# A change to a kernel

A Trainium2 kernel in raw Bass. Each change is traced through the code before it is run; then its result is given, and at the end why.

## The inputs

From the reference program:

~~~python
kernel_name = 'mk_audio_tower_d2_tok_audfeat512_r4_ba1c73'
~~~

The reference program's inputs, by name, type and shape:

~~~text
x: float32 [32, 750, 64]
L0_tok_W: float32 [1024, 128]
L0_tok_b: float32 [128]
L0_tok_gamma: float32 [128]
L0_tok_beta: float32 [128]
L0_attn_A_log: float32 [128, 16]
L0_attn_ln_gamma: float32 [128]
L0_attn_ln_beta: float32 [128]
L0_attn_delta_W: float32 [128, 1]
L0_attn_delta_b: float32 [1]
L0_attn_B_W: float32 [128, 2048]
L0_attn_B_b: float32 [2048]
L0_attn_C_W: float32 [128, 2048]
L0_attn_C_b: float32 [2048]
L0_attn_D_W: float32 [128, 128]
L0_attn_D_b: float32 [128]
L0_attn_D_scale: float32 [128]
L0_attn_key_W: float32 [128, 64]
L0_attn_key_b: float32 [64]
L0_attn_recall_W: float32 [64, 128]
L0_attn_recall_b: float32 [128]
L0_attn_gate_W: float32 [128, 1]
L0_attn_gate_b: float32 [1]
L0_attn_M: float32 [64, 64]
L0_ffn_w_gating: float32 [128, 6]
L0_ffn_gamma: float32 [128]
L0_ffn_w1: float32 [6, 128, 512]
L0_ffn_w2: float32 [6, 512, 128]
L1_attn_qkv_w: float32 [384, 128]
L1_attn_qkv_b: float32 [384]
L1_attn_rpb: float32 [16, 13]
L1_attn_proj_w: float32 [128, 128]
L1_attn_proj_b: float32 [128]
L1_ffn_router_w: float32 [11, 128]
L1_ffn_W1: float32 [6, 128, 341]
L1_ffn_b1: float32 [6, 341]
L1_ffn_W2: float32 [6, 341, 128]
L1_ffn_b2: float32 [6, 128]
~~~

## The kernel

This version passes the check below. Parts that the changes do not touch are left out, as marked.

~~~python
from contextlib import ExitStack
import concourse.bass as bass
from concourse import mybir
def audio_tower(nc, t, out):
    f32 = mybir.dt.float32
    f32r = mybir.dt.float32r
    ALU = mybir.AluOpType
    ACT = mybir.ActivationFunctionType
    AX = mybir.AxisListType.X
    B, L, D = out.shape
    CB = 4
    NCH = B // CB
    NP = NCH // 2
    CT = CB * L
    TOK = B * L
    G = L + 1
    NS = 16
    NE = 6
    HID = 512
    HT = HID // D
    FF = 341
    FT = 3
    FR = FF - 2 * D
    K = 7
    HEADS = 16
    OH = K * HEADS
    NPART = 11
    TS = 128
    NTILE = (TOK + NE * (TS - 1)) // TS
    NTILE += NTILE % 2
    NTHR = -(-TOK // TS)
    SCALE = float(D // HEADS) ** -0.5
    EPS = 1e-5
    SEG = [(s, min(512, TOK - s)) for s in range(0, TOK, 512)]
    NSEG = len(SEG)
# ... lines 36 to 43 left out
    with ctx:
        def sb(name, shape, dt=f32):
            return ctx.enter_context(nc.sbuf_tensor("s_" + name, shape, dt))
        def sem(name):
            return ctx.enter_context(nc.semaphore(name))
        xfm = sb("xfm", [128, TOK])
        xnfm = sb("xnfm", [128, TOK])
        H = sb("H", [L, B, D])
# ... lines 52 to 57 left out
        MR = sb("MR", [64, 128])
# ... lines 59 to 75 left out
        R_COLS = 10 * TOK + 1
        R = sb("R", [128, R_COLS])
        psum = ctx.enter_context(nc.psum_tensor("psum", [128, 8, 512], f32))
        x_sorted = nc.dram_tensor("x_sorted", (NTILE * TS, D), f32, kind="Internal").ap()
        y_sorted = nc.dram_tensor("y_sorted", (NTILE * TS, D), f32, kind="Internal").ap()
        taken = [0]
        def fresh():
            taken[0] = 0
        def take(*shape, parts=128):
            n = 1
            for s in shape:
                n *= s
            view = R[0:parts, taken[0]:taken[0] + n]
            taken[0] += n
            assert taken[0] <= R_COLS
            if len(shape) > 1:
                ax = "abcd"[:len(shape)]
                view = view.rearrange("p (" + " ".join(ax) + ") -> p " + " ".join(ax),
                                      **{x: s for x, s in zip(ax, shape)})
            return view
        def bank(b, parts=128, n=CT):
            return psum[0:parts, b, 0:n]
        def bank_tm(b):
            return psum[0:L, b, 0:CB * D].rearrange("p (j d) -> p j d", j=CB)
# ... lines 100 to 106 left out
        N_PREP = 11 * 16
        def wait_apart(eng, s, value):
            eng.wait_ge(s, value)
            eng.sem_inc(apart, 1)
        class Tally:
            def __init__(self, eng, s):
                self.eng, self.sem, self.base, self.n = eng, s, 0, 0
            def add(self, ins):
                self.n += 1
                return ins.then_inc(self.sem, 1)
            def wait(self, apart=False):
                (wait_apart(self.eng, self.sem, self.base + self.n) if apart
                 else self.eng.wait_ge(self.sem, self.base + self.n))
            def loop(self, trips, per):
                start = self.base + self.n
                with self.eng.Fori(0, trips) as i:
                    self.base, self.n = start + i * per, 0
                    yield i
                    assert self.n == per, (self.n, per)
                self.base, self.n = start + trips * per, 0
        def stage_end(eng, k):
            eng.drain().then_inc(stage_done, 1)
            eng.wait_ge(stage_done, 4 * k)
        def fm(tile, c):
            return tile[:, bass.ds(c * CT, CT)]
        def col(name, k=0):
            return cols[:, at[name] + k:at[name] + k + 1]
        class Norm:
            def __init__(self, tag, n):
                self.n = n
                self.var_ready = sem(tag + "_var_ready")
                self.rstd_ready = sem(tag + "_rstd_ready")
                self.xs_ready = sem(tag + "_xs_ready")
                self.xT_ready = sem(tag + "_xT_ready")
                self.xT_free = sem(tag + "_xT_free")
        def norm_stats(dve, nm, step, src, u):
            for j in range(CB):
                step.add(dve.bn_stats(stat[:, u, j, :], src[:, j, :]))
            step.wait(True)
            for j in range(CB):
                ins = dve.bn_aggr(mv[:, u, j, :], stat[:, u, j, :])
            ins.then_inc(nm.var_ready, 1)
        def norm_pool(pool, nm, step, u, ready, two):
            step.add(pool.tensor_scalar(pa[:, u, :], mv[:, u, :, 1], 1.0, EPS, ALU.mult, ALU.add))
            step.wait()
            last = pool.tensor_tensor(rstd[:, u, :], pa[:, u, :], mhalf[:, :], ALU.pow)
            if two:
                step.add(last)
                step.wait()
                step.add(pool.tensor_tensor(pa[:, u, :], rstd[:, u, :], rstd[:, u, :], ALU.mult))
                step.wait()
                step.add(pool.tensor_tensor(pa[:, u, :], pa[:, u, :], mv[:, u, :, 1], ALU.mult))
                step.wait(True)
                step.add(pool.tensor_scalar(pa[:, u, :], pa[:, u, :], 1.0, EPS, ALU.mult, ALU.add))
                step.wait()
                step.add(pool.tensor_tensor(pa[:, u, :], pa[:, u, :], mhalf[:, :], ALU.pow))
                step.wait()
                last = pool.tensor_tensor(rstd2[:, u, :], pa[:, u, :], rstd[:, u, :], ALU.mult)
            last.then_inc(ready, 1)
        def norm_apply(dve, nm, u, c, keep=None):
            dve.wait_ge(nm.xT_ready, nm.n * (c + 1))
            for w, r in ((0, rstd), (1, rstd2))[:2 if keep is not None else nm.n]:
                for j in range(CB):
                    dst = xs[:, u, w, j, :]
                    if w and keep is not None:
                        dst = keep[:, bass.ds(c * CB + j, 1), :].rearrange("p a d -> p (a d)")
                    ins = dve.tensor_scalar(dst, H[:, bass.ds(c * CB + j, 1), :].rearrange("p a d -> p (a d)"),
                                            mv[:, u, j, 0:1], r[:, u, j:j + 1], ALU.subtract, ALU.mult)
            ins.then_inc(nm.xs_ready, 1)
        def norm_transposes(pe, nm, u, c, banks):
            pe.wait_ge(nm.xs_ready, c + 1)
            for w in range(nm.n):
                pe.wait_ge(nm.xT_free, nm.n * c + w + 1)
                b = banks[w if nm.n == 2 else u]
                for j in range(CB):
                    ins = pe.transpose(psum[:, b, j * L:(j + 1) * L], xs[:, u, w, j, :], ident[0:L, 0:L])
                ins.then_inc(nm.xT_ready, 1)
        def norm_copies(act, nm, u, c, banks, scale=None, bias=None, dst=xfm):
            for w in range(nm.n):
                wait_apart(act, nm.xT_ready, 2 * nm.n + nm.n * c + w + 1)
                b = banks[w if nm.n == 2 else u]
                if w == 0:
                    ins = act.activation(fm(dst, c), bank(b), ACT.Copy)
                else:
                    ins = act.activation(fm(xnfm, c), bank(b), ACT.Identity, scale=scale,
                                         bias=0.0 if bias is None else bias)
                ins.then_inc(nm.xT_free, 1)
# ... lines 194 to 235 left out
        Y = take(TOK)
# ... lines 237 to 256 left out
        prio = sb("prio", [128, 16])
# ... lines 258 to 261 left out
        before = take(L, parts=L)
# ... lines 263 to 276 left out
        XN = take(B, D, parts=L)
# ... lines 278 to 297 left out
        OG = take(B, D, parts=L)
# ... lines 299 to 301 left out
        w_proj = take(D)
        sel = take(K, OH)
        spread = take(K, D, parts=OH)
        rpb_w = take(OH, parts=K)
        posc = take(CT, parts=K)
        qkv = take(2, 3, CT)
        prod = take(2, K, CT)
        S_fm = take(2, CT, parts=OH)
        P_tm = take(2, CB, OH, parts=L)
        P_fm = take(2, CT, parts=OH)
        pv = take(2, CT)
        pv_t = take(2, CT)
        mx = take(2, CB, HEADS, parts=L)
# ... lines 315 to 317 left out
        nE = Norm("e", 1)
        wE_ready = sem("wE_ready")
        qkv_mm, qkv_ready = sem("qkv_mm"), sem("qkv_ready")
        prod_r, S_mm, S_ready = sem("at_prod"), sem("S_mm"), sem("S_ready")
        ST_ready, sub_done, exp_done, P_ready = sem("ST_ready"), sem("sub_done"), sem("exp_done"), sem("P_ready")
        PT_ready, P_fm_ready = sem("PT_ready"), sem("P_fm_ready")
        pb_mm, pb_free, pv_ready = sem("pb_mm"), sem("pb_free"), sem("pv_ready")
        proj_mm = sem("proj_mm")
        v1 = take(NE, FF)
        v2 = take(NE, 2, D)
        v2b = take(NE, D, parts=FR)
        b1b = take(NE, parts=FR)
        b2 = take(D, parts=NE)
        pw = take(NE, parts=NPART)
        pwb = take(NE, D, parts=NPART)
        fh = take(3, FT, CT)
        facc = take(CT)
        fo = take(2, CB, D, parts=L)
        srep = take(CB)
        z = take(8, 16, parts=CB)
        zs = take(8, parts=CB)
        wcT = take(CB, parts=NPART)
        ew = take(NE, CB)
        ewT = take(CB, parts=NE)
        bb = take(CB)
        assert taken[0] <= R_COLS - B * D
        nF = Norm("f", 1)
        wF_ready = sem("wF_ready")
        srep_ready, lgt_mm, rt_max, rt_exp = sem("srep_ready"), sem("lgt_mm"), sem("rt_max"), sem("rt_exp")
        wc_dve, wcT_mm, wcT_ready = sem("wc_dve"), sem("wcT_mm"), sem("wcT_ready")
        ew_mm, ewT_ready, bb_mm = sem("ew_mm"), sem("ewT_ready"), sem("bb_mm")
        f_mm, f_free = sem("f_mm"), sem("f_free")
        fo_mm, fo_free = sem("fo_mm"), sem("fo_free")
        facc_ready, fT_ready, out_ready = sem("facc_ready"), sem("fT_ready"), sem("out_ready")
        out_done = [sem("out_done0"), sem("out_done1")]
        FFN = ([(1, e, j) for e in (0, 1, 2) for j in range(FT)]
               + [(2, e, j) for e in (0, 1) for j in range(FT)]
               + [(1, 3, j) for j in range(FT)] + [(2, 2, j) for j in range(FT)]
               + [(1, 4, j) for j in range(FT)] + [(2, 3, j) for j in range(FT)]
               + [(1, 5, j) for j in range(FT)] + [(2, e, j) for e in (4, 5) for j in range(FT)])
        NF = len(FFN)
        block = ctx.enter_context(nc.Block())
        @block.sync
        def _(sp):
            sp.dma_start(w_emb, t["w_emb"]).then_inc(wload, 16)
            sp.dma_start(cols[:, :], t["cols"]).then_inc(wload, 16)
            sp.dma_start(ident[:, :], t["ident"]).then_inc(wload, 16)
            sp.dma_start(rows[:, :, :], t["rows"]).then_inc(wload, 16)
            sp.dma_start(wprep[:, 0:3, :], t["w_full"]).then_inc(wload, 16)
            sp.dma_start(wprep[0:64, 3, :], t["key_WT"]).then_inc(wload, 16)
            sp.dma_start(wprep[0:64, 4, 0:64], t["M_T"]).then_inc(wload, 16)
            sp.dma_start(wprep[0:64, 5, :], t["recall_W"]).then_inc(wload, 16)
            sp.dma_start(keyb[:, :], t["key_b"]).then_inc(wload, 16)
            sp.dma_start(smallw[:, 0:NE + NPART], t["smallw"]).then_inc(wload, 16)
            sp.dma_start(prio[:, :], t["prio"]).then_inc(wload, 16)
            with sp.Fori(0, NP) as i:
                for u in range(2):
                    sp.wait_ge(y_mm, i * 2 + u + 1)
                    sp.dma_start(xg[:, u], t["xg"][bass.ds(i * 2 + u, 1)].rearrange("a p j n -> (a p) j n"))\
                        .then_inc(xg_ready[u], 16)
            with sp.Fori(0, NS // 2) as i:
                for u in range(2):
                    sp.wait_ge(w_split, i * 2 + u + 1)
                    sp.dma_start(wBC[:, u], t["wBC"][bass.ds(i * 2 + u, 1)].rearrange("a p w d -> (a p) w d"))\
                        .then_inc(wBC_ready[u], 16)
            sp.wait_ge(stage_done, 4 * 3)
            sp.dma_start(w1, t["w1"]).then_inc(w12_ready, 16)
            sp.dma_start(w2, t["w2"]).then_inc(w12_ready, 16)
            for dst, name in ((before, "before"), (thr, "thr"), (tile_no, "tile_no"), (rest, "rest")):
                sp.dma_start(dst, t[name]).then_inc(w12_ready, 16)
            sp.wait_ge(scat_done, 16 * B)
            with sp.Fori(0, NTILE // 2) as i:
                for u in range(2):
                    sp.wait_ge(xT_mm, i * 2 + u + 1)
                    sp.dma_start(xt[:, u], x_sorted[bass.ds((i * 2 + u) * TS, TS)]).then_inc(xt_ready[u], 16)
            sp.wait_ge(stage_done, 4 * 5)
            for dst, name in ((w_qkv, "w_qkv"), (w_proj, "w_proj"), (sel, "sel"), (spread, "spread"),
                              (rpb_w, "rpb_w"), (posc, "posc")):
                sp.dma_start(dst, t[name]).then_inc(wE_ready, 16)
            for dst, name in ((v1, "v1"), (v2, "v2"), (v2b, "v2b"), (b1b, "b1b"), (b2, "b2"), (pw, "pw"),
                              (pwb, "pwb")):
                sp.dma_start(dst, t[name]).then_inc(wF_ready, 16)
            with sp.Fori(0, NP) as i:
                for u in range(2):
                    sp.wait_ge(out_ready, i * 2 + u + 1)
                    sp.dma_start(out[bass.ds((i * 2 + u) * CB, CB)].rearrange("b l d -> l b d"), fo[:, u])\
                        .then_inc(out_done[u], 16)
            for u in range(2):
                sp.wait_ge(out_done[u], 16 * (NP + 1))
        @block.gpsimd
        def _(pool):
# ... lines 409 to 415 left out
            for i in step.loop(NP, 2 * 1 + 2 * 6):
# ... lines 417 to 419 left out
                for u in range(2):
                    wait_apart(pool, nA.var_ready, i * 2 + u + 1)
                    norm_pool(pool, nA, step, u, nA.rstd_ready, True)
            pool.wait_ge(fill_done, 16)
# ... lines 424 to 440 left out
            for i in step.loop(NP, 2 * 6):
                for u in range(2):
                    wait_apart(pool, nC.var_ready, i * 2 + u + 1)
                    norm_pool(pool, nC, step, u, nC.rstd_ready, True)
            stage_end(pool, 4)
# ... lines 446 to 456 left out
            for c in range(NCH + 1):
# ... lines 458 to 462 left out
                                                bass.IndirectOffsetOnAxis(ap=slot[:, b:b + 1], axis=0))\
                            .then_inc(og_ready[c % 2], 16)
                if c:
                    pool.wait_ge(nE.var_ready, c)
                    norm_pool(pool, nE, step, (c - 1) % 2, nE.rstd_ready, False)
            stage_end(pool, 6)
            for i in step.loop(NP, 2):
                for u in range(2):
                    wait_apart(pool, nF.var_ready, i * 2 + u + 1)
                    norm_pool(pool, nF, step, u, nF.rstd_ready, False)
            stage_end(pool, 7)
        @block.scalar
        def _(act):
            act.wait_ge(wload, N_PREP)
            act.activation(A_pos[:, :], cols[:, at["A_log"]:at["A_log"] + NS], ACT.Exp).then_inc(prep_act, 1)
            act.sem_inc(y_fm_ready, 2)
            act.sem_inc(nA.xT_free, 2)
            act.sem_inc(C_ready, 2)
            def bias_copy(i):
                for u in range(2):
                    act.wait_ge(y_mm, i * 2 + u + 3)
                    act.wait_ge(yT_ready, i * 2 + u + 1)
                    act.activation(y_fm[:, u], bank(u), ACT.Identity, bias=col("tok_b"), scale=1.0)\
                        .then_inc(y_fm_ready, 1)
# ... lines 487 to 493 left out
            stage_end(act, 1)
            act.wait_ge(delta_act, NCH)
            act.activation(dl[:, 1:1 + TOK], dl[:, 1:1 + TOK], ACT.Exp).then_inc(delta_act, 1)
            act.wait_ge(delta_act, NCH + 1)
            act.activation(dl[:, 1:1 + TOK], dl[:, 1:1 + TOK], ACT.Ln, bias=1.0, scale=1.0).then_inc(delta_act, 1)
            stage_end(act, 2)
            act.sem_inc(bc_free, 2)
            def decays(i):
                for u in range(2):
                    n = i * 2 + u
                    wait_apart(act, th_free, n + 1)
                    act.activation(th[:, u], dl[:, 1:1 + TOK], ACT.Tanh, scale=A_half[:, bass.ds(n, 1)])\
                        .then_inc(th_ready, 1)
                    wait_apart(act, ea_free, n + 1)
                    act.activation(ea, dl[:, 1:1 + TOK], ACT.Exp, scale=A_neg[:, bass.ds(n, 1)])\
                        .then_inc(ea_ready, 1)
                    wait_apart(act, ra_free, n + 1)
                    act.activation(ra[:, u], dl[:, 0:TOK], ACT.Exp, scale=A_pos[:, bass.ds(n, 1)])\
                        .then_inc(ra_ready, 1)
# ... lines 513 to 536 left out
            def gates(i):
                for u in range(2):
                    act.wait_ge(hm_mm, i * 2 + u + 1)
                    act.wait_ge(hm_free, i * 2 + u + 1)
                    act.activation(sig[:, u], bank(2 + u), ACT.Sigmoid, bias=col("gate_b"), scale=1.0)\
                        .then_inc(sig_ready, 1)
            with act.Fori(0, NP) as i:
# ... lines 544 to 546 left out
                for u in range(2):
                    act.wait_ge(lgF_mm, i * 2 + u + 1)
                    act.activation(lgF[:, u], bank(2 + u, NE), ACT.Copy).then_inc(lgF_ready, 1)
            stage_end(act, 4)
            act.wait_ge(rt_a, 1)
# ... lines 552 to 554 left out
            def gelu(t, u):
                act.wait_ge(hT_mm, t + 1)
                act.wait_ge(h_mm, t + 3)
                act.activation(hid[:, u], psum[:, 2 + u, 0:HID], ACT.Gelu).then_inc(hid_ready, 1)
            def rows_out(t, u, stored=None):
                if stored is not None:
                    act.wait_ge(ot_stored[u], stored)
                act.wait_ge(o_mm, t + 3)
                act.activation(ot[:, u], psum[:, 6 + u, 0:D], ACT.Copy).then_inc(ot_ready, 1)
# ... lines 564 to 585 left out
            def gelus(f, lo, hi):
                for layer, e, j in FFN[lo:hi]:
                    if layer == 1:
                        kk = D if j < 2 else FR
                        if j == 0:
                            act.wait_ge(fo_mm, f * NE + e + 1)
                        wait_apart(act, f_mm, (f * NE + e) * FT + j + 1)
                        act.activation(fh[0:kk, e % 3, j], bank(j % 2 if e % 2 == 0 else (j + 1) % 2, kk), ACT.Gelu,
                                       bias=col("b1", 2 * e + j) if j < 2 else b1b[:, e:e + 1], scale=1.0)\
                            .then_inc(f_free, 1)
# ... lines 596 to 629 left out
        def _(dve):
# ... lines 631 to 651 left out
            def seqs(tile, c):
                return tile[:, bass.ds(c * CB, CB), :]
            def row(k):
                return rows[0:L, k:k + 1, :].to_broadcast([L, CB, D])
            PER_A = 2 * (CB + 2 + CB)
# ... lines 657 to 730 left out
            PER_C = 2 * (1 + 1 + 4)
# ... lines 732 to 757 left out
            def per_e(x):
                return x.rearrange("p (b o) -> p b o", o=1).to_broadcast([L, B, NE])
            def tt(o, a, b, op):
                step.add(dve.tensor_tensor(o, a, b, op))
                step.wait()
# ... lines 763 to 787 left out
            def per_b(x):
                return x.rearrange("p (e o) -> p e o", o=1).to_broadcast([L, NE, B])
# ... lines 790 to 818 left out
            def tile_in(t, u):
                dve.wait_ge(h_mm, t + 1)
                dve.wait_ge(xT_mm, t + 3)
                dve.tensor_scalar(xeT[:, u], psum[:, u, 0:TS], col("ffn_gamma"), None, ALU.mult).then_inc(xeT_ready, 1)
            def hidden_copy(t, u):
                dve.wait_ge(o_mm, t + 1)
                dve.wait_ge(hT_mm, t + 3)
                dve.tensor_copy(hidT[:, u].rearrange("p j t -> p (j t)"), psum[:, 4 + u, 0:HID]).then_inc(hidT_ready, 1)
# ... lines 827 to 834 left out
            stage_end(dve, 5)
            def norm_loop(nm, add_experts=False):
                for i in step.loop(NP, 2 * (6 if add_experts else 4)):
                    for u in range(2):
# ... lines 839 to 847 left out
                    for u in range(2):
                        dve.wait_ge(nm.rstd_ready, i * 2 + u + 1)
                        norm_apply(dve, nm, u, i * 2 + u)
            norm_loop(nE, True)
            stage_end(dve, 6)
            dve.wait_ge(wF_ready, 7 * 16)
            dve.sem_inc(fo_free, 2)
            for u in range(2):
                dve.sem_inc(out_done[u], 16)
            E0, E1 = K // 2, L - K // 2
            def per_head(x):
                return x.rearrange("p j (h o) -> p j h o", o=1).to_broadcast([L, CB, HEADS, K])
            def windowed(u, o, other, k, op_out):
                q3 = other.rearrange("p (j l) -> p j l", j=CB)
                k3 = qkv[:, u, k].rearrange("p (j l) -> p j l", j=CB)
                o3 = op_out.rearrange("p (j l) -> p j l", j=CB)
                yield o3[:, :, E0:E1], q3[:, :, E0:E1], k3[:, :, o:o + E1 - E0]
                for lo, at_k in ((0, o), (E1, L - K + o)):
                    yield (o3[:, :, lo:lo + E0], q3[:, :, lo:lo + E0],
                           k3[:, :, at_k:at_k + 1].to_broadcast([128, CB, E0]))
            N = slice(0, NPART)
            zz = [z[:, k, N] for k in range(8)]
            s1 = [zs[:, k:k + 1] for k in range(8)]
            def ts(o, a, x, y, p, q=None):
                if q is None:
                    step.add(dve.tensor_scalar(o, a, x, None, p))
                else:
                    step.add(dve.tensor_scalar(o, a, x, y, p, q))
                step.wait()
            def red(o, a, op):
                step.add(dve.tensor_reduce(o, a, AX, op))
                step.wait()
            def first_largest(p, m, one):
                red(m, p, ALU.max)
                ts(zz[7], p, m, None, ALU.is_equal)
                tt(zz[7], zz[7], prio[0:CB, N], ALU.mult)
                red(s1[7], zz[7], ALU.max)
                ts(one, zz[7], s1[7], None, ALU.is_equal)
            def add_experts(f, lo, hi):
                for layer, e, j in FFN[lo:hi]:
                    if (layer, j) == (2, FT - 1):
                        dve.wait_ge(fo_mm, f * NE + e + 4)
                        for j in range(CB):
                            a = facc[:, j * L:(j + 1) * L]
                            p = psum[:, (2, 4)[e % 2], j * L:(j + 1) * L]
                            if e == 0:
                                ins = dve.tensor_scalar(a, p, ew[:, e, j:j + 1], bb[:, j:j + 1], ALU.mult, ALU.add)
                            else:
                                ins = dve.scalar_tensor_tensor(a, p, ew[:, e, j:j + 1], a, ALU.mult, ALU.add)
                            step.add(ins)
                        step.wait()
                        dve.sem_inc(facc_ready if e == NE - 1 else fo_free, 1)
                        if e == NE - 1:
                            dve.sem_inc(fo_free, 1)
            def store_chunk(g, u, turn):
                dve.wait_ge(fT_ready, g + 1)
                dve.wait_ge(out_done[u], 16 * (turn + 1))
                dve.tensor_tensor(fo[:, u], bank_tm(6), seqs(H, g), ALU.add).then_inc(out_ready, 1)
            def dve_chunk(c, u, turn, att=True, ffn=True, out=True):
                f = c - 1
                if ffn:
                    dve.wait_ge(lgt_mm, f + 1)
                    ts(zz[0], psum[0:CB, 5, 448:448 + NPART], 1.0 / L, None, ALU.mult)
                    red(s1[0], zz[0], ALU.max)
                    dve.tensor_scalar(zz[0], zz[0], s1[0], None, ALU.subtract).then_inc(rt_max, 1)
                if att:
                    dve.wait_ge(qkv_ready, c * 3 + 3)
                    for o in range(K):
                        for dst, a, b in windowed(u, o, qkv[:, u, 0], 1, prod[:, u, o]):
                            ins = dve.tensor_tensor(dst, a, b, ALU.mult)
                        ins.then_inc(prod_r, 1)
                if ffn:
                    dve.wait_ge(rt_exp, f + 1)
                    red(s1[1], zz[1], ALU.add)
                    step.add(dve.reciprocal(s1[1], s1[1]))
                    step.wait()
                    ts(zz[1], zz[1], s1[1], None, ALU.mult)
                    first_largest(zz[1], s1[2], zz[2])
                    step.add(dve.scalar_tensor_tensor(zz[3], zz[2], -2.0, zz[1], ALU.mult, ALU.add))
                    step.wait()
                    first_largest(zz[3], s1[3], zz[4])
                    tt(s1[4], s1[2], s1[3], ALU.add)
                    step.add(dve.reciprocal(s1[4], s1[4]))
                    step.wait()
                    step.add(dve.tensor_scalar(zz[2], zz[2], s1[2], s1[4], ALU.mult, ALU.mult))
                    step.add(dve.tensor_scalar(zz[4], zz[4], s1[3], s1[4], ALU.mult, ALU.mult))
                    step.wait()
                    dve.tensor_tensor(zz[5], zz[2], zz[4], ALU.add).then_inc(wc_dve, 1)
                if out:
                    store_chunk(c - 2, u, turn - 1)
                if att:
                    s4 = psum[0:L, 5, 0:CB * OH].rearrange("p (j o h) -> p j h o", j=CB, o=K)
                    p4 = P_tm[:, u].rearrange("p j (o h) -> p j h o", o=K)
                    dve.wait_ge(ST_ready, c + 1)
                    step.add(dve.tensor_reduce(mx[:, u], s4, AX, ALU.max))
                    step.wait()
                    dve.tensor_tensor(p4, s4, per_head(mx[:, u]), ALU.subtract).then_inc(sub_done, 1)
                if ffn:
                    dve.wait_ge(wcT_mm, f + 1)
                    dve.tensor_copy(wcT, psum[0:NPART, 5, 460:460 + CB]).then_inc(wcT_ready, 1)
                    dve.wait_ge(ew_mm, f + 1)
                    step.add(dve.tensor_copy(ewT, psum[0:NE, 5, 488:488 + CB]))
                    step.add(dve.tensor_copy(ew, psum[:, 5, 464:464 + NE * CB].rearrange("p (e b) -> p e b", e=NE)))
                    step.wait()
                    dve.scalar_tensor_tensor(ewT, ewT, 1e-6, ewT, ALU.is_gt, ALU.mult).then_inc(ewT_ready, 1)
                    step.add(dve.scalar_tensor_tensor(ew, ew, 1e-6, ew, ALU.is_gt, ALU.mult))
                    dve.wait_ge(bb_mm, f + 1)
                    step.add(dve.tensor_copy(bb, psum[:, 5, 492:492 + CB]))
                    step.wait()
                if att:
                    dve.wait_ge(exp_done, c + 1)
                    step.add(dve.tensor_reduce(sm[:, u], p4, AX, ALU.add))
                    step.wait()
                    step.add(dve.reciprocal(sm[:, u], sm[:, u]))
                    step.wait()
                    dve.tensor_tensor(p4, p4, per_head(sm[:, u]), ALU.mult).then_inc(P_ready, 1)
                if ffn:
                    add_experts(f, 0, 17)
                if att:
                    for o in range(K):
                        dve.wait_ge(pb_mm, c * K + o + 1)
                        dst_t = pv[:, u] if o == 0 else pv_t[:, o % 2]
                        for dst, a, b in windowed(u, o, bank(6 + o % 2), 2, dst_t):
                            ins = dve.tensor_tensor(dst, a, b, ALU.mult)
                        ins.then_inc(pb_free, 1)
                        if o:
                            dve.wait_ge(pb_free, c * K + o + 1)
                            step.add(dve.tensor_tensor(pv[:, u], pv[:, u], pv_t[:, o % 2], ALU.add))
                            step.wait()
                        if ffn:
                            add_experts(f, 17 + o, 18 + o)
                    dve.sem_inc(pv_ready, 1)
                    if ffn:
                        add_experts(f, 24, 27)
                    dve.wait_ge(proj_mm, c + 1)
                    step.add(dve.tensor_tensor(at_tmp, bank_tm(3), row(2), ALU.add))
                    step.wait()
                    step.add(dve.tensor_tensor(seqs(H, c), seqs(H, c), at_tmp, ALU.add))
                    step.wait(True)
                    norm_stats(dve, nF, step, seqs(H, c), u)
                    dve.wait_ge(nF.rstd_ready, c + 1)
                    norm_apply(dve, nF, u, c)
                if ffn:
                    add_experts(f, 27 if att else 17, NF)
                if att:
                    dve.wait_ge(nF.xT_free, c + 3)
                    dve.tensor_reduce(srep, fm(xnfm, c).rearrange("p (b l) -> p b l", b=CB), AX, ALU.add)\
                        .then_inc(srep_ready, 1)
            dve_chunk(0, 0, 0, ffn=False, out=False)
            before_1 = step.n
# ... lines 998 to 1005 left out
        def _(pe):
# ... lines 1007 to 1016 left out
            def embed(i):
                for u in range(2):
                    c = i * 2 + u
                    pe.wait_ge(xg_ready[u], 16 * (i + 1))
                    pe.wait_ge(y_fm_ready, c + 1)
                    x4 = xg[:, u].rearrange("p j (b g) -> p j b g", b=CB)
                    for n in range(8):
                        j, h = n // 2, n % 2
                        ins = pe.matmul(bank(u).rearrange("p (b l) -> p b l", b=CB), w_emb[:, j, h, :],
                                        x4[:, j, :, h:h + L], start=(n == 0), stop=(n == 7))
                    ins.then_inc(y_mm, 1)
            def to_tm(i):
                for u in range(2):
                    c = i * 2 + u
                    pe.wait_ge(y_fm_ready, c + 3)
                    pe.wait_ge(yT_free, c + 1)
                    for j in range(CB):
                        ins = pe.transpose(bank_tm(2 + u)[:, j, :], y_fm[:, u, j * L:(j + 1) * L], ident[:, :])
                    ins.then_inc(yT_ready, 1)
            def to_fm(nm, i, banks):
                for u in range(2):
                    norm_transposes(pe, nm, u, i * 2 + u, banks)
# ... lines 1039 to 1047 left out
            with pe.Fori(0, NP) as i:
                for u in range(2):
                    c = i * 2 + u
                    pe.matmul(bank(u), wprep[:, 1, :], fm(xnfm, c), start=True, stop=True).then_inc(delta_mm, 1)
                    pe.wait_ge(delta_act, c + 1)
            stage_end(pe, 2)
# ... lines 1054 to 1056 left out
            def states(n, u, k):
                for s, (a, w) in enumerate(SEG):
                    pe.wait_ge(bc_free, n * 2 * NSEG + k * NSEG + s + 1)
                    o = psum[:, 6 + s % 2, 0:w]
                    pe.matmul(o, w_hi[:, u, k, :], xn_lo[:, a:a + w], start=True, stop=False)
                    pe.matmul(o, w_lo[:, u, k, :], xn_hi[:, a:a + w], start=False, stop=False)
                    pe.matmul(o, w_hi[:, u, k, :], xn_hi[:, a:a + w], start=False, stop=True).then_inc(bc_mm, 1)
            def add_state(n, u, last=False):
                pe.wait_ge(prod_ready, n + 1)
                for s, (a, w) in enumerate(SEG):
                    ins = pe.matmul(psum[:, s, 0:w], ident[:, :], bufC[:, u, a:a + w], start=False, stop=last,
                                    skip_group_check=True)
                ins.then_inc(C_free, 1)
            def state_pair(i, first=False):
                if not first:
                    add_state(i * 2 - 2, 0)
                    add_state(i * 2 - 1, 1)
                for u in range(2):
                    pe.wait_ge(w_split, 2 + i * 2 + u + 1)
                    states(i * 2 + u, u, 0)
                    states(i * 2 + u, u, 1)
# ... lines 1078 to 1117 left out
            def tile_in(t, u):
                pe.wait_ge(xt_ready[u], 8 * (t - u) + 16)
                pe.transpose(psum[:, u, 0:TS], xt[:, u], ident[:, :]).then_inc(xT_mm, 1)
            e_new = [pe.alloc_register("e_new0"), pe.alloc_register("e_new1")]
            e_old = [pe.alloc_register("e_old0"), pe.alloc_register("e_old1")]
            def next_expert(t, u, keep=True):
                if keep:
                    pe.reg_mov(e_old[u], e_new[u])
                pe.reg_load(e_new[u], tile_e[0:1, bass.ds(t, 1)])
            def expert(reg):
                return pe.snap(reg, min_val=0, max_val=NE - 1)
            def layer1(t, u, e):
                pe.wait_ge(xeT_ready, t + 1)
                pe.wait_ge(hid_ready, t + 1)
                pe.matmul(psum[:, 2 + u, 0:HID], xeT[:, u], w1[:, bass.ds(e, 1), :].rearrange("p a h -> p (a h)"),
                          start=True, stop=True).then_inc(h_mm, 1)
            def turn(t, u):
                pe.wait_ge(hid_ready, t + 3)
                for j in range(HT):
                    ins = pe.transpose(psum[:, 4 + u, j * TS:(j + 1) * TS], hid[:, u, j * D:(j + 1) * D], ident[:, :])
                ins.then_inc(hT_mm, 1)
            def layer2(t, u, e):
                pe.wait_ge(hidT_ready, t + 1)
                pe.wait_ge(ot_ready, t + 1)
                for j in range(HT):
                    ins = pe.matmul(psum[:, 6 + u, 0:D], hidT[:, u, j], w2[:, bass.ds(e, 1), j].rearrange("p a d -> p (a d)"),
                                    start=(j == 0), stop=(j == HT - 1))
                ins.then_inc(o_mm, 1)
# ... lines 1146 to 1148 left out
            def moe_step(t, u, more=True):
                layer1(t, u, expert(e_new[u]))
                if more:
                    next_expert(t + 1, 1 - u)
                    tile_in(t + 1, 1 - u)
                turn(t - 1, 1 - u)
                layer2(t - 2, u, expert(e_old[u]))
# ... lines 1156 to 1180 left out
            pe.sem_inc(fo_mm, 3)
            def ffn(f, lo, hi):
                for layer, e, j in FFN[lo:hi]:
                    kk = D if j < 2 else FR
                    if layer == 1:
                        pe.wait_ge(f_free, (f * NE + e) * FT + j + 1)
                        pe.matmul(bank(j % 2 if e % 2 == 0 else (j + 1) % 2, kk), v1[:, e, j * D:j * D + kk],
                                  fm(xnfm, f), start=True, stop=True).then_inc(f_mm, 1)
                    else:
                        if j == 0:
                            pe.wait_ge(fo_free, f * NE + e + 1)
                            pe.wait_ge(f_free, 2 + (f * NE + e) * FT + FT)
                        w = v2[:, e, j, :] if j < 2 else v2b[:, e, :]
                        ins = pe.matmul(bank((2, 4)[e % 2]), w, fh[0:kk, e % 3, j], start=(j == 0), stop=(j == FT - 1))
                        if j == FT - 1:
                            ins.then_inc(fo_mm, 1)
            def result_tm(g):
                pe.wait_ge(facc_ready, g + 1)
                for j in range(CB):
                    ins = pe.transpose(bank_tm(6)[:, j, :], facc[:, j * L:(j + 1) * L], ident[:, :])
                ins.then_inc(fT_ready, 1)
            def pe_chunk(c, u, att=True, ffn_=True, out=True):
                f = c - 1
                if att:
                    for k, b in enumerate((6, 7, 3)):
                        pe.matmul(bank(b), w_qkv[:, k, :], fm(xfm, c), start=True, stop=True).then_inc(qkv_mm, 1)
                if ffn_:
                    pe.wait_ge(srep_ready, f + 1)
                    pe.matmul(psum[0:CB, 5, 448:448 + NPART], srep, smallw[:, NE:NE + NPART], start=True, stop=True)\
                        .then_inc(lgt_mm, 1)
                    ffn(f, 0, 2)
                for o in range(K):
                    if att:
                        pe.wait_ge(prod_r, c * K + o + 1)
                        pe.matmul(bank(3, OH), sel[:, o, :], prod[:, u, o], start=(o == 0), stop=False)
                    if ffn_:
                        ffn(f, 2 + o, 3 + o)
                if att:
                    pe.matmul(bank(3, OH), rpb_w, posc, start=False, stop=True).then_inc(S_mm, 1)
                if out:
                    result_tm(c - 2)
                if ffn_:
                    wait_apart(pe, wc_dve, f + 1)
                    pe.transpose(psum[0:NPART, 5, 460:460 + CB], z[:, 5, 0:NPART], ident[0:CB, 0:CB]).then_inc(wcT_mm, 1)
                    ffn(f, 9, 11)
                if att:
                    pe.wait_ge(S_ready, c + 1)
                    for j in range(CB):
                        ins = pe.transpose(psum[0:L, 5, j * OH:(j + 1) * OH], S_fm[:, u, j * L:(j + 1) * L],
                                           ident[0:OH, 0:OH])
                    ins.then_inc(ST_ready, 1)
                if ffn_:
                    ffn(f, 11, 14)
                    pe.wait_ge(wcT_ready, f + 1)
                    for e in range(NE):
                        pe.matmul(psum[:, 5, 464 + e * CB:464 + (e + 1) * CB], pwb[:, e, :], wcT, start=True, stop=True)
                    pe.matmul(psum[0:NE, 5, 488:488 + CB], pw, wcT, start=True, stop=True).then_inc(ew_mm, 1)
                    ffn(f, 14, 16)
                    pe.wait_ge(ewT_ready, f + 1)
                    pe.matmul(psum[:, 5, 492:492 + CB], b2, ewT, start=True, stop=True).then_inc(bb_mm, 1)
                    ffn(f, 16, 17)
                if att:
# ... lines 1243 to 1248 left out
                if att:
                    pe.wait_ge(P_fm_ready, c + 1)
                    for o in range(K):
                        if o >= 2:
                            pe.wait_ge(pb_free, c * K + o - 1)
                        elif o == 0 and out:
                            pe.wait_ge(out_ready, c - 1)
                        pe.matmul(bank(6 + o % 2), spread[:, o, :], P_fm[:, u], start=True, stop=True).then_inc(pb_mm, 1)
                        if ffn_:
                            ffn(f, 19 + o, 20 + o)
                    if ffn_:
                        ffn(f, 26, 28)
                    pe.wait_ge(pv_ready, c + 1)
                    for j in range(CB):
                        ins = pe.matmul(bank_tm(3)[:, j, :], pv[:, u, j * L:(j + 1) * L], w_proj,
                                        start=True, stop=True)
                    ins.then_inc(proj_mm, 1)
                    if ffn_:
                        ffn(f, 28, NF)
# ... lines 1268 to 1275 left out
            pe_chunk(NCH, 0, att=False)
            pe.wait_ge(out_ready, NCH - 1)
            result_tm(NCH - 1)
            stage_end(pe, 7)
def kernel(**inp):
# ... lines 1281 to 1284 left out
    B, S, C = a["x"].shape
    L = (S - 16) // 8 + 1
    G, D, CB, NS, NE, K, HEADS = L + 1, 128, 4, 16, 6, 7, 16
    f = np.float32
    def c_(x):
        return np.ascontiguousarray(x)
# ... lines 1291 to 1315 left out
    TOK = B * L
    NTILE = (TOK + NE * 127) // 128
# ... lines 1318 to 1332 left out
    sel = np.zeros((D, K, K * HEADS), f)
# ... lines 1334 to 1340 left out
    t["posc"] = c_(np.tile((first[None] == np.arange(K)[:, None]).astype(f), (1, CB)))
# ... lines 1342 to 1357 left out
    aps = {k: nc.dram_tensor("in_" + k, v.shape, f32, kind="ExternalInput").ap() for k, v in t.items()}
    out = nc.dram_tensor("out_0", (B, L, D), f32, kind="ExternalOutput").ap()
# ... lines 1360 to 1363 left out
~~~

## The check

Each version is built for the chip and then run in the instruction-level simulator with its race detector on. The run must end, and the outputs must be finite and agree with the reference within bounds. A version can fail by a data race, a semaphore race, a deadlock, NaN or inf, wrong values, a read of memory that it has not written, or a refusal by the build. The simulator fills memory that was never written with NaN and refuses most reads of bytes that still belong to an earlier tile.

## Change 1, to the kernel above

~~~diff
--- before.py
+++ after.py
@@ -305,7 +305,7 @@
         rpb_w = take(OH, parts=K)
         posc = take(CT, parts=K)
         qkv = take(2, 3, CT)
-        prod = take(2, K, CT)
+        prod = take(K, CT)
         S_fm = take(2, CT, parts=OH)
         P_tm = take(2, CB, OH, parts=L)
         P_fm = take(2, CT, parts=OH)
@@ -321,7 +321,7 @@
         prod_r, S_mm, S_ready = sem("at_prod"), sem("S_mm"), sem("S_ready")
         ST_ready, sub_done, exp_done, P_ready = sem("ST_ready"), sem("sub_done"), sem("exp_done"), sem("P_ready")
         PT_ready, P_fm_ready = sem("PT_ready"), sem("P_fm_ready")
-        pb_mm, pb_free, pv_ready = sem("pb_mm"), sem("pb_free"), sem("pv_ready")
+        pb_mm, pb_free = sem("pb_mm"), sem("pb_free")
         proj_mm = sem("proj_mm")
         v1 = take(NE, FF)
         v2 = take(NE, 2, D)
@@ -332,6 +332,7 @@
         pwb = take(NE, D, parts=NPART)
         fh = take(3, FT, CT)
         facc = take(CT)
+        ftmp = take(2, CT)
         fo = take(2, CB, D, parts=L)
         srep = take(CB)
         z = take(8, 16, parts=CB)
@@ -344,11 +345,13 @@
         nF = Norm("f", 1)
         wF_ready = sem("wF_ready")
         srep_ready, lgt_mm, rt_max, rt_exp = sem("srep_ready"), sem("lgt_mm"), sem("rt_max"), sem("rt_exp")
-        wc_dve, wcT_mm, wcT_ready = sem("wc_dve"), sem("wcT_mm"), sem("wcT_ready")
-        ew_mm, ewT_ready, bb_mm = sem("ew_mm"), sem("ewT_ready"), sem("bb_mm")
+        wc_ready, wcT_mm, wcT_ready = sem("wc_ready"), sem("wcT_mm"), sem("wcT_ready")
+        ew_mm, ewT_ready, bb_mm, ew_ready = sem("ew_mm"), sem("ewT_ready"), sem("bb_mm"), sem("ew_ready")
+        pv_add = sem("pv_add")
+        facc_add = sem("facc_add")
         f_mm, f_free = sem("f_mm"), sem("f_free")
         fo_mm, fo_free = sem("fo_mm"), sem("fo_free")
-        facc_ready, fT_ready, out_ready = sem("facc_ready"), sem("fT_ready"), sem("out_ready")
+        fT_ready, out_ready = sem("fT_ready"), sem("out_ready")
         out_done = [sem("out_done0"), sem("out_done1")]
         FFN = ([(1, e, j) for e in (0, 1, 2) for j in range(FT)]
                + [(2, e, j) for e in (0, 1) for j in range(FT)]
@@ -466,10 +469,42 @@
                     pool.wait_ge(nE.var_ready, c)
                     norm_pool(pool, nE, step, (c - 1) % 2, nE.rstd_ready, False)
             stage_end(pool, 6)
-            for i in step.loop(NP, 2):
-                for u in range(2):
-                    wait_apart(pool, nF.var_ready, i * 2 + u + 1)
+            def add_experts(f, lo, hi, first_wait=None):
+                for layer, e, j in FFN[lo:hi]:
+                    if (layer, j) == (2, FT - 1):
+                        if e == 0 and first_wait is not None:
+                            wait_apart(pool, fT_ready, first_wait)
+                        wait_apart(pool, fo_free, f * NE + e + 3)
+                        if e:
+                            wait_apart(pool, facc_add, f * NE + e + 2)
+                        a3, t3 = (x.rearrange("p (j l) -> p j l", j=CB) for x in (facc, ftmp[:, e % 2]))
+                        other = bb.rearrange("p (j o) -> p j o", o=1).to_broadcast([D, CB, L]) if e == 0 else a3
+                        pool.tensor_tensor(a3, t3, other, ALU.add).then_inc(facc_add, 1)
+            def pool_chunk(c, u, att=True, ffn=True, out=True):
+                f = c - 1
+                if ffn:
+                    add_experts(f, 0, 17, c - 1 if out else None)
+                if att:
+                    for o in range(1, K):
+                        wait_apart(pool, pb_free, c * K + o + 1)
+                        pool.tensor_tensor(pv[:, u], pv[:, u], pv_t[:, o % 2], ALU.add).then_inc(pv_add, 1)
+                        if ffn:
+                            add_experts(f, 16 + o, 17 + o)
+                        if o < K - 1:
+                            wait_apart(pool, pv_add, c * (K - 1) + o)
+                    if ffn:
+                        add_experts(f, 23, 27)
+                    wait_apart(pool, nF.var_ready, c + 1)
                     norm_pool(pool, nF, step, u, nF.rstd_ready, False)
+                if ffn:
+                    add_experts(f, 27 if att else 17, NF)
+            pool_chunk(0, 0, ffn=False, out=False)
+            before_1 = step.n
+            pool_chunk(1, 1, out=False)
+            for i in step.loop(NP - 1, 2 * (step.n - before_1)):
+                for u in range(2):
+                    pool_chunk(i * 2 + 2 + u, u)
+            pool_chunk(NCH, 0, att=False)
             stage_end(pool, 7)
         @block.scalar
         def _(act):
@@ -852,6 +887,7 @@
             stage_end(dve, 6)
             dve.wait_ge(wF_ready, 7 * 16)
             dve.sem_inc(fo_free, 2)
+            dve.sem_inc(facc_add, 2)
             for u in range(2):
                 dve.sem_inc(out_done[u], 16)
             E0, E1 = K // 2, L - K // 2
@@ -879,26 +915,19 @@
                 step.wait()
             def first_largest(p, m, one):
                 red(m, p, ALU.max)
-                ts(zz[7], p, m, None, ALU.is_equal)
-                tt(zz[7], zz[7], prio[0:CB, N], ALU.mult)
+                step.add(dve.scalar_tensor_tensor(zz[7], p, m, prio[0:CB, N], ALU.is_equal, ALU.mult))
+                step.wait()
                 red(s1[7], zz[7], ALU.max)
                 ts(one, zz[7], s1[7], None, ALU.is_equal)
-            def add_experts(f, lo, hi):
+            def weigh_experts(f, lo, hi):
                 for layer, e, j in FFN[lo:hi]:
                     if (layer, j) == (2, FT - 1):
+                        dve.wait_ge(facc_add, f * NE + e + 1)
                         dve.wait_ge(fo_mm, f * NE + e + 4)
-                        for j in range(CB):
-                            a = facc[:, j * L:(j + 1) * L]
-                            p = psum[:, (2, 4)[e % 2], j * L:(j + 1) * L]
-                            if e == 0:
-                                ins = dve.tensor_scalar(a, p, ew[:, e, j:j + 1], bb[:, j:j + 1], ALU.mult, ALU.add)
-                            else:
-                                ins = dve.scalar_tensor_tensor(a, p, ew[:, e, j:j + 1], a, ALU.mult, ALU.add)
-                            step.add(ins)
-                        step.wait()
-                        dve.sem_inc(facc_ready if e == NE - 1 else fo_free, 1)
-                        if e == NE - 1:
-                            dve.sem_inc(fo_free, 1)
+                        w = ew[:, e].rearrange("p (j o) -> p j o", o=1).to_broadcast([D, CB, L])
+                        dve.tensor_tensor(ftmp[:, e % 2].rearrange("p (j l) -> p j l", j=CB),
+                                          bank((2, 4)[e % 2]).rearrange("p (j l) -> p j l", j=CB), w, ALU.mult)\
+                            .then_inc(fo_free, 1)
             def store_chunk(g, u, turn):
                 dve.wait_ge(fT_ready, g + 1)
                 dve.wait_ge(out_done[u], 16 * (turn + 1))
@@ -912,10 +941,17 @@
                     dve.tensor_scalar(zz[0], zz[0], s1[0], None, ALU.subtract).then_inc(rt_max, 1)
                 if att:
                     dve.wait_ge(qkv_ready, c * 3 + 3)
+                    q3, k3 = (qkv[:, u, k].rearrange("p (j l) -> p j l", j=CB) for k in (0, 1))
+                    p4 = prod.rearrange("p o (j l) -> p o j l", j=CB)
+                    for lo, w0 in ((0, 0), (E1, L - K)):
+                        dve.tensor_tensor(
+                            p4[:, :, :, lo:lo + E0],
+                            q3[:, :, lo:lo + E0].rearrange("p (o j) l -> p o j l", o=1).to_broadcast([D, K, CB, E0]),
+                            k3[:, :, w0:w0 + K].rearrange("p j (o l) -> p o j l", l=1).to_broadcast([D, K, CB, E0]),
+                            ALU.mult)
                     for o in range(K):
-                        for dst, a, b in windowed(u, o, qkv[:, u, 0], 1, prod[:, u, o]):
-                            ins = dve.tensor_tensor(dst, a, b, ALU.mult)
-                        ins.then_inc(prod_r, 1)
+                        dve.tensor_tensor(p4[:, o, :, E0:E1], q3[:, :, E0:E1], k3[:, :, o:o + E1 - E0], ALU.mult)\
+                            .then_inc(prod_r, 1)
                 if ffn:
                     dve.wait_ge(rt_exp, f + 1)
                     red(s1[1], zz[1], ALU.add)
@@ -926,13 +962,11 @@
                     step.add(dve.scalar_tensor_tensor(zz[3], zz[2], -2.0, zz[1], ALU.mult, ALU.add))
                     step.wait()
                     first_largest(zz[3], s1[3], zz[4])
+                    step.add(dve.tensor_tensor(zz[2], zz[2], zz[4], ALU.add))
                     tt(s1[4], s1[2], s1[3], ALU.add)
                     step.add(dve.reciprocal(s1[4], s1[4]))
                     step.wait()
-                    step.add(dve.tensor_scalar(zz[2], zz[2], s1[2], s1[4], ALU.mult, ALU.mult))
-                    step.add(dve.tensor_scalar(zz[4], zz[4], s1[3], s1[4], ALU.mult, ALU.mult))
-                    step.wait()
-                    dve.tensor_tensor(zz[5], zz[2], zz[4], ALU.add).then_inc(wc_dve, 1)
+                    dve.scalar_tensor_tensor(zz[5], zz[2], s1[4], zz[1], ALU.mult, ALU.mult).then_inc(wc_ready, 1)
                 if out:
                     store_chunk(c - 2, u, turn - 1)
                 if att:
@@ -951,9 +985,10 @@
                     step.wait()
                     dve.scalar_tensor_tensor(ewT, ewT, 1e-6, ewT, ALU.is_gt, ALU.mult).then_inc(ewT_ready, 1)
                     step.add(dve.scalar_tensor_tensor(ew, ew, 1e-6, ew, ALU.is_gt, ALU.mult))
+                    step.wait()
                     dve.wait_ge(bb_mm, f + 1)
-                    step.add(dve.tensor_copy(bb, psum[:, 5, 492:492 + CB]))
-                    step.wait()
+                    dve.tensor_copy(bb, psum[:, 5, 492:492 + CB]).then_inc(ew_ready, 1)
+                    dve.wait_ge(ew_ready, f + 1)
                 if att:
                     dve.wait_ge(exp_done, c + 1)
                     step.add(dve.tensor_reduce(sm[:, u], p4, AX, ALU.add))
@@ -962,23 +997,20 @@
                     step.wait()
                     dve.tensor_tensor(p4, p4, per_head(sm[:, u]), ALU.mult).then_inc(P_ready, 1)
                 if ffn:
-                    add_experts(f, 0, 17)
+                    weigh_experts(f, 0, 17)
                 if att:
                     for o in range(K):
                         dve.wait_ge(pb_mm, c * K + o + 1)
+                        if o >= 3:
+                            dve.wait_ge(pv_add, c * (K - 1) + o - 2)
                         dst_t = pv[:, u] if o == 0 else pv_t[:, o % 2]
                         for dst, a, b in windowed(u, o, bank(6 + o % 2), 2, dst_t):
                             ins = dve.tensor_tensor(dst, a, b, ALU.mult)
                         ins.then_inc(pb_free, 1)
-                        if o:
-                            dve.wait_ge(pb_free, c * K + o + 1)
-                            step.add(dve.tensor_tensor(pv[:, u], pv[:, u], pv_t[:, o % 2], ALU.add))
-                            step.wait()
                         if ffn:
-                            add_experts(f, 17 + o, 18 + o)
-                    dve.sem_inc(pv_ready, 1)
+                            weigh_experts(f, 17 + o, 18 + o)
                     if ffn:
-                        add_experts(f, 24, 27)
+                        weigh_experts(f, 24, 27)
                     dve.wait_ge(proj_mm, c + 1)
                     step.add(dve.tensor_tensor(at_tmp, bank_tm(3), row(2), ALU.add))
                     step.wait()
@@ -988,7 +1020,7 @@
                     dve.wait_ge(nF.rstd_ready, c + 1)
                     norm_apply(dve, nF, u, c)
                 if ffn:
-                    add_experts(f, 27 if att else 17, NF)
+                    weigh_experts(f, 27 if att else 17, NF)
                 if att:
                     dve.wait_ge(nF.xT_free, c + 3)
                     dve.tensor_reduce(srep, fm(xnfm, c).rearrange("p (b l) -> p b l", b=CB), AX, ALU.add)\
@@ -1195,7 +1227,7 @@
                         if j == FT - 1:
                             ins.then_inc(fo_mm, 1)
             def result_tm(g):
-                pe.wait_ge(facc_ready, g + 1)
+                pe.wait_ge(facc_add, g * NE + NE + 2)
                 for j in range(CB):
                     ins = pe.transpose(bank_tm(6)[:, j, :], facc[:, j * L:(j + 1) * L], ident[:, :])
                 ins.then_inc(fT_ready, 1)
@@ -1212,7 +1244,7 @@
                 for o in range(K):
                     if att:
                         pe.wait_ge(prod_r, c * K + o + 1)
-                        pe.matmul(bank(3, OH), sel[:, o, :], prod[:, u, o], start=(o == 0), stop=False)
+                        pe.matmul(bank(3, OH), sel[:, o, :], prod[:, o], start=(o == 0), stop=False)
                     if ffn_:
                         ffn(f, 2 + o, 3 + o)
                 if att:
@@ -1220,7 +1252,7 @@
                 if out:
                     result_tm(c - 2)
                 if ffn_:
-                    wait_apart(pe, wc_dve, f + 1)
+                    wait_apart(pe, wc_ready, f + 1)
                     pe.transpose(psum[0:NPART, 5, 460:460 + CB], z[:, 5, 0:NPART], ident[0:CB, 0:CB]).then_inc(wcT_mm, 1)
                     ffn(f, 9, 11)
                 if att:
@@ -1258,7 +1290,7 @@
                             ffn(f, 19 + o, 20 + o)
                     if ffn_:
                         ffn(f, 26, 28)
-                    pe.wait_ge(pv_ready, c + 1)
+                    pe.wait_ge(pv_add, c * (K - 1) + K - 1)
                     for j in range(CB):
                         ins = pe.matmul(bank_tm(3)[:, j, :], pv[:, u, j * L:(j + 1) * L], w_proj,
                                         start=True, stop=True)
~~~

### Trace

1. Hunks in order.
   - `prod` loses its two slots and becomes `take(K, CT)`.
   - `pv_ready`, `facc_ready` and `wc_dve` go. `wc_ready`, `ew_ready`, `pv_add` and `facc_add` come.
   - `ftmp = take(2, CT)` is new.
   - GpSimd gets `add_experts` and `pool_chunk` (facc sums, pv sums, the F norm).
   - DVE preloads `facc_add` by 2, and `first_largest` is fused.
   - `weigh_experts` reads bank 2 or 4, writes `ftmp`, and increments `fo_free`.
   - The edge products become two wide instructions.
   - The gate formula is shortened, and `bb` gets its own semaphore.
   - The pv loop drops its adds.
   - PE waits on `facc_add`, `prod_r`, `wc_ready` and `pv_add`.

2. Space: R loses 7·CT columns from `prod` and gains 2·CT from `ftmp`, so the total shrinks and the asserts hold. Semaphores grow by one net. The printed uses of the removed names are all replaced; act_chunk is left out and is not guessed at.

3. Can DVE overwrite the single `prod` while PE reads it? In chunk c PE reads `prod[:, o]` before its projection matmuls. DVE ends chunk c only after `dve.wait_ge(proj_mm, c + 1)`. The Trainium skill page on TensorE states that MATMULs complete in program order, so all seven `sel` reads are over before chunk c+1 writes. Closed.

4. Edge products: E0=3, E1=L-3. The old code took k column `o` for lo=0 and `L - K + o` for lo=E1. The new slice `w0:w0 + K` with w0=0 or L-K gives the same column at index o. Shapes are [128,7,4,3] on all three operands: q repeats over o, k repeats over l. That is three free dims, as in `per_head`, which already feeds `tensor_tensor`. All operands are in SBUF from partition 0. The two edge writes carry no increment, but they precede the o=0 middle write. The engine queue is strict FIFO and the old triple also put its increment on the last instruction. Middle plus edges cover 0..L-1. The name `p4` is rebound to `P_tm` before its later uses.

5. The gate: `(p == m) * prio` equals the old pair of instructions. `zz[2]` becomes the sum of two one-hots, ordered before its read by the `step.wait()` in `tt`. The result is (onehot1+onehot2)·(1/(s2+s3))·p, and p at the marked places is s2 or s3. Same value. `prio`, `z` and `zs` all start at partition 0.

6. The pv chain at chunk c: DVE o=0 writes `pv[:, u]` and `pb_free` becomes 7c+1. o=1 writes `pv_t[:,1]`, giving 7c+2. GpSimd o=1 waits for 7c+2, adds, and `pv_add` becomes 6c+1; it waits for that value before o=2, which orders its own read after write. DVE o=3 waits for 6c+1, so the read of slot 1 is over. o=4 waits 6c+2 for slot 0, and o=6 waits 6c+4. PE waits `c * (K - 1) + K - 1` = 6c+6, all six adds. In the next chunk o=1 and o=2 reuse `pv_t` without a `pv_add` wait: does anything order them? DVE has passed `proj_mm` c+1, which follows PE's wait for 6c+6. Closed.

7. Did `pv_ready` also guard PSUM banks 6 and 7? PE overwrites both with the next chunk's qkv. `pv_add` 6c+6 needs GpSimd's last add, which needs `pb_free` 7c+7, so both bank reads are complete.

8. The facc chain, with n = 6f+e. DVE weighs n after `facc_add` ≥ n+1. With 2 preloaded that is n-1 adds, so n-2 is done and slot e%2 is free; 6 is even, so alternation holds across chunks. n=0 and n=1 pass on the preload. The weigh raises `fo_free` to n+3. GpSimd waits for n+3, then for n+2 on `facc_add` if e, meaning adds up to n-1. PE waits `fo_free` ≥ n+1 before rewriting the bank, meaning weigh n-2 is done, which was the last reader of that bank.

9. Does add e=0 overwrite `facc` before the transposes read it? It waits `fT_ready` ≥ c-1 = f, that is, `result_tm(f-1)` is done. For c=1 there is none. `result_tm(g)` waits 6g+8 = 2 + 6(g+1), exactly all adds of g. For the final chunk NCH, first_wait is NCH-1, supplied by `result_tm(NCH-2)` in the same PE chunk. The last `result_tm(NCH-1)` waits 6·NCH+2, the full total.

10. `bb`: GpSimd reads it at e=0. Its writer waits `ew_ready`, then weighs e=0 and increments `fo_free`, so the read is after the write. Overwrite for f: DVE earlier waited at weigh (f-1,5) for 6(f-1)+6, which includes add (f-1,0). `ew` has `step.wait()` before its first weigh. Closed.

11. Deadlock by placement: the last-of-expert indices in `FFN` are 11, 14, 20, 26, 32 and 35. DVE visits 11 and 14 before the pv loop, 20 after o=3, 26 in 24..27, and 32 and 35 at the end. GpSimd visits 11 and 14, then 20 at o=4 (16+4..17+4), 26 in 23..27, the norm, then 32 and 35. Ranges 0..17, 17..23, 23..27, 27..36 leave no gap. At o=4 GpSimd needs DVE's weigh of 20, issued after o=3. DVE o=5 needs `pv_add` 6c+3, already made. DVE's weigh of 26 needs add e=1, made before the loop. The norm needs `var_ready`, which DVE issues after weigh 26 and `proj_mm`, and GpSimd's add 6 precedes both of its waits there. PE's `result_tm(c-2)` needs adds that GpSimd finished at the end of its chunk c-1. No cycle.

12. Can the `facc_add` preload race? GpSimd's first increment needs `fo_free` ≥ 3, which needs a weigh issued after the preload. `pv_add` has one incrementer. No ambiguous wait appears.

13. Tally: each GpSimd chunk with attention adds one step; the loop takes 2·(step.n - before_1) = 2, and chunks 0 and 1 are unrolled. The assert holds. DVE's loop lines are left out; the count taken from `before_1` suggests the same form.

14. Operand rules: GpSimd touches `facc`, `ftmp`, `bb`, `pv` and `pv_t`, all in SBUF; bank reads stay on DVE with one PSUM input. Each core stays in its own partitions. `ftmp` is fully written, 4·L = CT columns, before its first read.

15. No fault is found. The riskiest accesses are GpSimd's in-place sum on `facc`, closed by `wait_apart(pool, fT_ready, first_wait)` and the `facc_add` wait, and the reuse of single `prod`, closed by `proj_mm`. The remaining doubt is in the left-out lines. A pass is forecast.

Verdict before the run: it passes the check (chance of passing: 85 in 100).

### Result

The version passed the check.

## Why change 1 passed

A near version failed with a data race:

~~~text
RaceCondition: Single-core race (core 0)
READ(s_R) without proper synchronization with prior op WRITE(s_R) which is Pool instruction #304, but this READ is only synchronized with Pool instructions through #303.
Prior Instruction I-726 :  PL TensorTensor out=[dt.float32@s_R_set+20635:[[29441, 128], [1, 368]]] in=[dt.float32@s_R_set+21003:[[29441, 128], [1, 368]], dt.float32@s_R_set+22935:[[29441, 128], [1, 4], [0, 92]]] op=AluOpType.add  update:S[facc_add]++1
[cut]
~~~

From that version to this one:

~~~diff
--- before.py
+++ after.py
@@ -476,4 +476,6 @@
                             wait_apart(pool, fT_ready, first_wait)
                         wait_apart(pool, fo_free, f * NE + e + 3)
+                        if e:
+                            wait_apart(pool, facc_add, f * NE + e + 2)
                         a3, t3 = (x.rearrange("p (j l) -> p j l", j=CB) for x in (facc, ftmp[:, e % 2]))
                         other = bb.rearrange("p (j o) -> p j o", o=1).to_broadcast([D, CB, L]) if e == 0 else a3
~~~

The easiest place to break is the running sum that moves to GpSimd. For e > 0, `pool.tensor_tensor(a3, t3, other, ALU.add)` reads `facc` through `other = a3`, and the instruction that wrote it is the previous add on the same queue. Each add raises `facc_add`. With DVE's preload of 2, `wait_apart(pool, facc_add, f * NE + e + 2)` is met only when all 6f+e earlier adds have completed.

The near version lacks only this wait. Its message names Pool instruction #304, a write that takes in `ftmp` slot 0 at 21003 and a broadcast [1, 4], [0, 92] operand. That is the e=0 add with `bb`, writing `facc` at 20635. The reading instruction is cut from the message, but the repair adds a wait only before GpSimd's adds with e > 0, which points to the e=1 add, synchronized only through #303. The `fo_free` wait there proves DVE's weighing, not GpSimd's own previous add.

The rule comes from the message together with the repair, which adds a wait on GpSimd for GpSimd's own add: a read needs synchronization with the write before it, even on one engine's queue.

For e=0 the operand is `bb`, so no sum is read. The overwrite of the previous chunk's `facc` is held by `wait_apart(pool, fT_ready, first_wait)`, since `result_tm` itself waits for `g * NE + NE + 2`.

On a chip. No chip run of this version is shown, and a pass in the simulator leaves that open.

The trace in hindsight. The forecast was right. Steps 8 and 9 decided it: step 8 counts the `facc_add` wait as covering adds up to n-1, and step 9 covers the e=0 overwrite. Step 15 names the in-place sum on `facc` as riskiest, and the near version's message bears that out. Step 4 partly leaned on what the old triple did. Steps 2 and 13 left open the uses of names in act_chunk and DVE's loop count; the pass settles both for the build and the simulator.

To carry over. When an accumulation moves to GpSimd, check that each add that reads the sum waits for a count that shows the add before it complete, preload included, or has an explicit drain between; a wait on the engine that feeds it does not order the accumulator's own read after write unless that engine's own waits already show that add complete.
